# A change to a kernel

A Trainium2 kernel in raw Bass. Each change is traced through the code before it is run; then its result is given, and at the end why.

## The kernel

This version passes the check below. Parts that the changes do not touch are left out, as marked.

~~~python
import concourse.bass as bass
from concourse import mybir
from contextlib import ExitStack
def build_gnn(nc, x, src, dst, etype, wc, wn, bias0, self_w, self_b, rel_w, rel_b, ln1_w, ln1_b, w1, b1, w2, b2,
              ln2_w, ln2_b, out):
    fp32, fp16, i32 = mybir.dt.float32, mybir.dt.float16, mybir.dt.int32
    ALU, ACT, AX = mybir.AluOpType, mybir.ActivationFunctionType, mybir.AxisListType
    N, D = x.shape
    E = src.shape[0]
    R = rel_w.shape[0]
    F = w1.shape[1]
    P = 128
    EPS = 1e-5
    BR = 125
    NB = N // BR
    KD, KF = D // P, F // P
    EP = 125
    EC = E // EP
    assert NB * BR == N and EP * EC == E and R == 4 and D == 512 and F == 1024
# ... lines 20 to 23 left out
    PAIR = 2 * P
    NP = (E + NB * (PAIR - 1)) // PAIR
    T = 2 * NP
    DONE = [NP * (j + 1) // NB for j in range(NB)]
# ... lines 28 to 31 left out
    assert NP <= WIDE and 4 * WIDE <= 512
    SORTS = -(-EC // BATCH)
    ONEHOTS = T // BATCH
    REP = 8
# ... lines 36 to 58 left out
    LISTS_C = NP + 1
# ... lines 60 to 64 left out
    def slots_at(step, after):
        return [j for j in range(NB) if DONE[j] + after == step]
    def halves_at(step):
        return [(j, h) for j in range(NB) for h in range(2 * R) if DONE[j] + HALF + h == step]
    def units_at(step):
        return [(j, m) for j in range(NB) for m in range(R) if DONE[j] + HALF + 2 * m + 2 == step]
    GROUPS = [[0, 1], [2, 3], [4, 5], [6], [7], [8], [9]]
    BASE = [DONE[g[-1]] for g in GROUPS]
    GROUP_OF = {j: (g, a) for g, slots in enumerate(GROUPS) for a, j in enumerate(slots)}
    HALF_C = 6
    RATE = [3 - len(g) for g in GROUPS]
    BEHIND = [7, 7, 7, 7, 3, 3, 3]
    def w1_at(step):
        return [(g, f) for g in range(len(GROUPS)) for f in range(KF)
                if BASE[g] + HALF_C + f // RATE[g] == step]
    def w2_at(step):
        return [(j, f) for g, slots in enumerate(GROUPS) for a, j in enumerate(slots) for f in range(KF)
                if BASE[g] + HALF_C + BEHIND[g] + (a * (KF + 2) + f) // 2 == step]
    def out_at(step):
# ... lines 84 to 89 stand in the diff
    W2_AT = {j: n for n, j in enumerate(W2_ORDER)}
    assert W2_ORDER == list(range(NB))
    SPLIT_C = [2, 6, 10, 14]
    NORM_AT = {("h1", j): j for j in range(NB)}
    for s in range(NP + 40):
        for j in slots_at(s, -1):
            NORM_AT["x1", j] = len(NORM_AT)
        for j in out_at(s):
            NORM_AT["y", j] = len(NORM_AT)
    TRU = {"rank0": 0, "scale_a": 1, "scale_b": 2, "rank1": 3}
    for s in range(NP + TAIL):
        if s == SCALE_C:
            TRU["scale_c"] = len(TRU)
        for j in slots_at(s, TRANS):
# ... lines 104 to 112 stand in the diff
    ctx = ExitStack()
    with ctx:
        def sb(name, shape, dt=fp32):
            return ctx.enter_context(nc.sbuf_tensor(name, shape, dt))
        def ps(name, shape, dt=fp32):
            return ctx.enter_context(nc.psum_tensor(name, shape, dt))
        def sem(name):
            return ctx.enter_context(nc.semaphore(name))
        def words(shape, dt):
            n = 1
            for size in shape[1:]:
                n *= size
            return -(-(n * (2 if dt == fp16 else 4)) // 32) * 8
        def zone(name, *uses):
            got, most = [], 0
            for use in uses:
                with ExitStack() as stack:
                    got += [stack.enter_context(nc.sbuf_tensor(n, s, d)) for n, s, d in use]
                most = max(most, sum(words(s, d) for _, s, d in use))
            sb(name, [P, most])
            return got
        CW = D + 2
        XA = sb("XA", [P, NB, D])
        def rank_scratch(l):
            return [(f"mask{l}", [EP, NB, EC], fp16), (f"seen{l}", [EP, NB, EC], fp16),
                    (f"place{l}", [EP, NB, EC], fp32), ("reach0", [1, NP, NB], fp16)]
        ACC0, mask0, seen0, place0 = zone("zone_acc0", [("ACC0", [P, NB, CW], fp32)], rank_scratch(0)[:3])
        ACC1, H0, raw1, raw2 = zone("zone_acc1", [("ACC1", [P, NB, CW], fp32)], [("H0", [P, NB, D], fp32)],
                                    [("raw1", [P, KD * D], fp32), ("raw2", [P, KD * D], fp32)])
        ACC = [ACC0, ACC1]
        def h1T(j, part):
            return ACC0[:, j, :].bitcast(fp16)[:, part * KD * BR:(part + 1) * KD * BR]
        REL_W, wn_raw, wc_raw, WN_P, p2_rep, W1_P, W2_P = zone(
            "zone_weights", [("REL_W", [P, R, 2, KD, D], fp16)],
# ... lines 147 to 154 stand in the diff
                                    [("GP", [P, 2, 2, KF, 2 * BR], fp16), ("gl", [P, 4, 2 * BR], fp32)])
        WC_P, h1, xT = zone("zone_h1", [("WC_P", [P, 2, KD, D], fp16)],
                                 [("h1", [P, 2, D], fp32)],
                                 [("xT", [P, 2, 2, KD, 2 * BR], fp16)])
        rows = sb("rows", [P, RING, 2 * D], fp16)
        onehot = sb("onehot", [P, 2, BATCH, P], fp16)
        plain, tileh, paid, LN1W, LN1B, LN2W, B2, LN2B, ob, mask1, seen1, place1, reach0 = zone(
            "zone_sort", [("plain", [P, 2, BATCH, PAIR], fp16), ("tileh", [P, BATCH, WIDE], fp16),
# ... lines 163 to 169 stand in the diff
        segf = sb("segf", [EP, EC])
        pay2 = sb("pay2", [EP, 2, EC])
        blk16, p116 = (sb(n, [EP, EC], fp16) for n in ("blk16", "p116"))
        gidx = sb("gidx", [P, 2, T], i32)
        seg_rep = sb("seg_rep", [P, T, REP], fp16)
        mask, seen, place, reach = ([a, b] for a, b in (
            (mask0, mask1), (seen0, seen1), (place0, place1), (reach0, reach1)))
        BIAS = sb("BIAS", [P, D], fp16)
        SEL = sb("SEL", [P, R + 2, BR], fp16)
        b1_sb = sb("b1_sb", [P, KF])
        ln1_sb = sb("ln1_sb", [P, 2, KD])
        junk = sb("junk", [P, KF])
        b1_sum = sb("b1_sum", [P, 1])
        ident = sb("ident", [P, P])
        iota16 = sb("iota16", [P, PAIR], fp16)
        iota_f = sb("iota_f", [P, P])
        index_p = sb("index_p", [P, 1])
        zeros16 = sb("zeros16", [P, 4 * WIDE], fp16)
        ones16 = sb("ones16", [P, P], fp16)
        upper16 = sb("upper16", [P, P], fp16)
        twos = sb("twos", [P, P])
        sel_at = sb("sel_at", [P, 2])
        last = sb("last", [EP, NB + 1], fp16)
        counts16 = sb("counts16", [EP, NB], fp16)
# ... lines 194 to 196 left out
        less, lessn = (sb(n, [P, NB, NB], d) for n, d in (("less", fp16), ("lessn", fp32)))
        key_f = sb("key_f", [1, NP])
        key_row = sb("key_row", [1, 2, NP], i32)
        ids_f = sb("ids_f", [1, 4, NB])
        ids = sb("ids", [1, 4, NB], i32)
# ... lines 202 to 207 left out
        S = s_i[:, 0, :].bitcast(fp32)
        RS = s_i[:, 1, :].bitcast(fp32)
        K = sb("K", [P, 14])
        K_WN, K_WC, K_SELF, K_REL, K_MSG, K_X, K_PRE, K_G, K_OUT, K_BIAS, K_MIN = 0, 1, 2, 3, 7, 8, 9, 10, 11, 12, 13
# ... lines 212 to 217 left out
        inv = sb("inv", [P, NB])
# ... lines 219 to 221 left out
        mm = [ps(f"mm{n}", [P, 512]) for n in range(2)]
# ... lines 223 to 228 left out
        dve_step, act_step = sem("dve_step"), sem("act_step")
        keys_made, placed = sem("keys_made"), sem("placed")
        counts_made = sem("counts_made")
        tr_ready, tr_free = sem("tr_ready"), sem("tr_free")
        mm_ready, mm_free = sem("mm_ready"), sem("mm_free")
# ... lines 234 to 258 left out
        x1_made, xT_high, xT_low = sem("x1_made"), sem("xT_high"), sem("xT_low")
        gelu_made, g_high, g_low = sem("gelu_made"), sem("g_high"), sem("g_low")
        w2_ready, w2_free = sem("w2_ready"), sem("w2_free")
        y_ready = sem("y_ready")
# ... lines 263 to 269 left out
        def _(sp):
            for n, e in enumerate((src, dst, etype)):
                for lo, hi in ((0, 112), (112, EP)):
                    sp.dma_start(edges[lo:hi, n, :], e[lo * EC:hi * EC].rearrange("(p j) -> p j", j=EC)
# ... lines 274 to 279 left out
            sp.dma_start(bias_raw[0:1, :], bias0.rearrange("(o n) -> o n", o=1)).then_inc(small_in, 16)
            sp.dma_start(bias_raw[1:R + 1, :], rel_b[:, :]).then_inc(small_in, 16)
            sp.dma_start(bias_raw[R + 1:R + 2, :], self_b.rearrange("(o n) -> o n", o=1)).then_inc(small_in, 16)
            sp.dma_start(b1_sb[:, :], b1.rearrange("(k p) -> p k", p=P), allow_slow_non_contiguous=True
                         ).then_inc(small_in, 16)
            for n, v in enumerate((ln1_w, ln1_b)):
                sp.dma_start(ln1_sb[:, n, :], v.rearrange("(p k) -> p k", k=KD)).then_inc(small_in, 16)
# ... lines 287 to 298 left out
            for b in range(NB):
# ... lines 300 to 303 left out
                for lo, hi in SPLITS:
                    sp.dma_start(beta_table[b * BR + lo:b * BR + hi, :], beta_out[lo:hi, b % 3, :]
# ... lines 306 to 309 left out
            for j in range(NB):
                sp.wait_ge(keys_made, 1)
                at = sp.value_load(ids[0:1, 0, j:j + 1], min_val=0, max_val=NB - 1)
                for m in range(R):
                    sp.wait_ge(msg_low, R * j + m + 1)
                    for lo, hi in SPLITS:
                        sp.dma_start(message_rows[lo:hi, bass.ds(at, 1), m * 2 * D:(m + 1) * 2 * D],
# ... lines 317 to 327 left out
            for j in range(NB):
                sp.wait_ge(keys_made, 2)
                at = sp.value_load(ids[0:1, 1, j:j + 1], min_val=0, max_val=NB - 1)
                sp.wait_ge(y_ready, j + 1)
                for lo, hi in SPLITS:
                    sp.dma_start(outb[lo:hi, bass.ds(at, 1), :], ob[lo:hi, j % 2, :].unsqueeze(1)
# ... lines 334 to 337 left out
        def _(pool):
# ... lines 339 to 358 left out
            for b in range(NB):
                nc.gpsimd.memset(ACC0[0:BR, b, :], 0.0).then_inc(acc_clear, 1)
            for l in range(2):
# ... lines 362 to 368 left out
                def gather(t):
# ... lines 370 to 372 left out
                    nc.gpsimd.indirect_dma_start(
                        rows[:, n % RING, :], None, tables[l],
                        bass.IndirectOffsetOnAxis(gidx[:, l, t:t + 1], 0)).then_inc(row_in[n % RING], 16)
                for t in range(2 * LEAD):
                    gather(t)
                for i in range(NP + (TAIL, 40)[l]):
                    for t in range(2 * (i + LEAD), min(2 * (i + LEAD) + 2, T)):
                        gather(t)
                    for j in slots_at(i - LAG, -1):
# ... lines 382 to 386 left out
        def _(act):
            steps = [0]
            def done(ins):
                ins.then_inc(act_step, 1)
                steps[0] += 1
                act.wait_ge(act_step, steps[0])
            def square_sum(of, to):
                return nc.scalar.activation(of, of, ACT.Square, accum_out=to)
            def seg_scales(l, n):
# ... lines 396 to 398 left out
                for c in range(min(BY_ACT[l][n], EC - n * BATCH)):
                    col = n * BATCH + c
                    ins = nc.scalar.activation(paid[0:EP, n % 2, c, 1, :], tileh[0:EP, c, :], ACT.Copy,
                                               scale=pay2[:, l, col:col + 1])
                ins.then_inc(paid_2, 1)
            def reps(l):
                act.wait_ge(reps_wanted, l + 1)
                nc.scalar.copy(p1_rep[:, :, :], p116[:, :].unsqueeze(2).to_broadcast([EP, EC, REP])
                               ).then_inc(reps_made, 1)
            def norm_sums(c):
                act.wait_ge(x_in[c], 32)
                for b in range(*XCUT[c]):
                    ins = nc.scalar.activation(H0[0:BR, b, :], XA[0:BR, b, :], ACT.Copy,
# ... lines 412 to 419 left out
            def norm_relu(c):
                act.wait_ge(rstd0, c + 1)
                for b in range(*XCUT[c]):
                    nc.scalar.activation(H0[0:BR, b, :], XA[0:BR, b, :], ACT.Relu, scale=lnsum[0:BR, 3, b:b + 1],
# ... lines 424 to 427 left out
            nc.scalar.activation(squares[:, 0:KD * D], wn_raw[:, :, :].rearrange("p k n -> p (k n)"), ACT.Square,
# ... lines 429 to 432 left out
            nc.scalar.activation(WN_P[:, 0], wn_raw[:, :, :], ACT.Copy, scale=S[:, WN:WN + 1]).then_inc(w_high, 1)
# ... lines 434 to 438 left out
            def h0T_split(b):
                act.wait_ge(h0T_ready, b + 1)
                nc.scalar.activation(h0T[:, 0, b, :], pair[b % 2][:, 0:KD * BR], ACT.Copy, scale=HS
                                     ).then_inc(h0T_high, 1)
            def beta_split(b):
                act.wait_ge(mm_ready, b + 1)
                if b >= 3:
                    act.wait_ge(beta_stored[b % 3], 32 * (b // 3))
                nc.scalar.activation(beta_out[0:BR, b % 3, 0:D], mm[b % 2][0:BR, :], ACT.Copy, scale=TO_TABLE
# ... lines 448 to 452 left out
            for n in range(SORTS):
# ... lines 454 to 462 left out
                if n == SUMS_A[0] + 1:
                    act.wait_ge(wc_in, 16)
                    nc.scalar.activation(squares[:, KD * D:2 * KD * D], wc_raw[:, :, :].rearrange("p k n -> p (k n)"),
                                         ACT.Square, accum_out=tp[:, WC:WC + 1])
                if n == SUMS_A[1] + 1:
                    act.wait_ge(small_in, 16 * 6)
                    act.wait_ge(cleared, 1)
                    nc.scalar.activation(BIAS[0:R + 2, :], bias_raw[:, :], ACT.Square, accum_out=bsq[:, :])
# ... lines 471 to 476 left out
                if n == SCALE_B + 4:
                    act.wait_ge(scales_made, 2)
                    nc.scalar.activation(BIAS[0:R + 2, :], bias_raw[:, :], ACT.Copy, scale=K[0:R + 2, K_BIAS:K_BIAS + 1]
                                         ).then_inc(w_high, 1)
                    nc.scalar.activation(WC_P[:, 0], wc_raw[:, :, :], ACT.Copy, scale=S[:, WC:WC + 1]
                                         ).then_inc(w_high, 1)
            def transposed(j):
                act.wait_ge(tr_ready, TRU["h1", j] + 1)
                act.wait_ge(x_kept, j + 1)
                nc.scalar.activation(h1T(j, 0), tr[:, 0:KD * BR], ACT.Copy, scale=HS).then_inc(hT_high, 1)
            for i in range(NP + TAIL):
                if i in SPLIT_B:
# ... lines 489 to 497 left out
                    to = REL_W[:, q, 0] if q < R else SELF_W[:, 0]
                    nc.scalar.activation(to, raws[RAWS[n]][:, :].rearrange("p (k n) -> p k n", k=KD), ACT.Copy,
                                         scale=S[:, REL + q:REL + q + 1]).then_inc(w_high, 1)
# ... lines 501 to 511 left out
                if 22 <= i < 22 + NB:
                    nc.scalar.activation(ACC1[0:BR, i - 22, :], zeros16[0:BR, 0:1].to_broadcast([BR, CW]), ACT.Copy
                                         ).then_inc(acc_clear, 1)
                for j in slots_at(i, LAG):
# ... lines 516 to 519 left out
                    done(nc.scalar.activation(shift[0:BR, j % 2:j % 2 + 1], negmu[0:BR, j % 2:j % 2 + 1], ACT.Copy,
                                              scale=r))
                    nc.scalar.activation(h1[0:BR, j % 2, :], ACC0[0:BR, j, 0:D], ACT.Relu, scale=r,
                                         bias=shift[0:BR, j % 2:j % 2 + 1]).then_inc(h1_made, 1)
                for j in slots_at(i, TRANS + 1):
                    transposed(j)
                for j, m in units_at(i):
                    u = MMU_B + R * j + m
                    act.wait_ge(mm_ready, u + 1)
                    if j >= 2 and m == 0:
                        act.wait_ge(msg_stored[j % 2], 32 * R * (j // 2))
                    nc.scalar.activation(msg_out[0:BR, j % 2, m, 0:D], mm[u % 2][0:BR, :], ACT.Copy,
                                         scale=K[0:BR, K_REL + m:K_REL + m + 1]).then_inc(msg_high, 1)
                if i in SORT_OF:
# ... lines 534 to 551 stand in the diff
                    raw = raws[0]
                    act.wait_ge(raw_in[0], 16 * (RAW_USE[n] + 1))
                    if q == 0:
                        act.wait_ge(scales_made, 3)
                    h = q % 2
                    if q < 2:
                        to, k = W1_P[:, 0, 2 * h:2 * h + 2], W1C
                        ins = nc.scalar.activation(to, raw[:, :].rearrange("p (k n) -> p k n", k=2), ACT.Copy,
                                                   scale=S[:, k:k + 1])
                    else:
                        to, k = W2_P[:, 0, 4 * h:4 * h + 4], W2C
                        ins = nc.scalar.activation(to, raw[:, :].rearrange("p (k n) -> p k n", k=4), ACT.Copy,
                                                   scale=S[:, k:k + 1])
                    ins.then_inc(w_high, 1)
                for j in slots_at(i, TRANS + 1):
# ... lines 567 to 587 stand in the diff
        def _(dve):
            steps = [0]
            def mark(ins):
                ins.then_inc(dve_step, 1)
                steps[0] += 1
                return steps[0]
            def settle():
                dve.wait_ge(dve_step, steps[0])
            def done(ins):
                mark(ins)
                settle()
            V = nc.vector
            def rank_blocks(l):
                seg, other = edges[:, l, :], edges[:, 1 - l, :]
# ... lines 602 to 608 left out
            def rank_masks(l):
# ... lines 610 to 612 left out
                if l == 0:
                    done(V.tensor_scalar(pay2[:, l, :], segf[:, :], 1.0, None, ALU.add))
                    mark(V.tensor_copy(p2_rep[:, :, :], pay2[:, l, :].unsqueeze(2).to_broadcast([EP, EC, REP])))
# ... lines 616 to 620 left out
            def rank_scan(l):
                done(V.tensor_tensor_scan(seen[l][:, :, :].rearrange("p k j -> p (k j)"),
                                          ones16[0:EP, 0:1].to_broadcast([EP, NB * EC]),
                                          mask[l][:, :, :].rearrange("p k j -> p (k j)"), 0.0, ALU.mult, ALU.add))
                done(V.tensor_copy(last[:, 1:NB + 1], seen[l][:, :, EC - 1]))
                V.tensor_tensor(counts16[:, :], last[:, 1:NB + 1], last[:, 0:NB], ALU.subtract).then_inc(counts_made, 1)
            def rank_order(l):
                dve.wait_ge(tr_ready, TRU[f"rank{l}"] + 1)
                below, total = tr[0:EP, 0:NB], tr[:, NB:2 * NB]
                n, v, at = npairs[:, l, :], order[:, l, :], start[:, l, :]
# ... lines 631 to 635 left out
                done(V.tensor_tensor(less[:, :, :], v.unsqueeze(1).to_broadcast(others),
                                     v.unsqueeze(2).to_broadcast(others), ALU.is_lt))
                done(V.tensor_tensor(lessn[:, :, :], less[:, :, :], n.unsqueeze(1).to_broadcast(others), ALU.mult))
                done(V.tensor_reduce(at, lessn[:, :, :], AX.X, ALU.add))
                done(V.scalar_tensor_tensor(out=place_at[0:EP, l, :], in0=at[0:EP], scalar=float(PAIR), in1=below,
                                            op0=ALU.mult, op1=ALU.add))
                V.sem_inc(tr_free, 1)
                done(V.scalar_tensor_tensor(out=place_at[0:EP, l, :], in0=place_at[0:EP, l, :], scalar=-1.0,
                                            in1=last[:, 0:NB], op0=ALU.add, op1=ALU.subtract))
            def rank_places(l, ks):
                for k in ks:
                    mark(V.scalar_tensor_tensor(out=place[l][:, k, :], in0=seen[l][:, k, :],
                                                scalar=place_at[0:EP, l, k:k + 1], in1=mask[l][:, k, :], op0=ALU.add,
# ... lines 649 to 658 left out
            def rank_rows(l):
                mark(V.tensor_scalar(ib[:, :], ia[:, :], 8, None, ALU.logical_shift_right))
                done(V.tensor_scalar(ia[:, :], ia[:, :], PAIR - 1, None, ALU.bitwise_and))
                mark(V.tensor_copy(row_rep[:, :, :], ia[:, :].unsqueeze(2).to_broadcast([EP, EC, REP])))
            def rank_tiles(l):
                done(V.tensor_copy(tile_rep[:, :, :], ib[:, :].unsqueeze(2).to_broadcast([EP, EC, REP])))
            def rank_keys(l):
                done(V.tensor_reduce(slot[:, l, :], less[:, :, :], AX.X, ALU.add))
                done(V.tensor_tensor(ends[:, l, :], start[:, l, :], npairs[:, l, :], ALU.add))
                done(V.tensor_tensor(reach[l][:, :, :], ends[0:1, l, :].unsqueeze(1).to_broadcast([1, NP, NB]),
                                     iota_f[0:1, 0:NP].unsqueeze(2).to_broadcast([1, NP, NB]), ALU.is_le))
                done(V.tensor_reduce(key_f[:, :], reach[l][:, :, :], AX.X, ALU.add))
                done(V.tensor_scalar(key_row[:, l, :], key_f[:, :], float(NB - 1), None, ALU.min))
            def rank_ids(l):
                done(V.tensor_tensor(less[0:1, :, :], slot[0:1, l, :].unsqueeze(1).to_broadcast([1, NB, NB]),
                                     iota_f[0:1, 0:NB].unsqueeze(2).to_broadcast([1, NB, NB]), ALU.is_equal))
                done(V.tensor_tensor(lessn[0:1, :, :], less[0:1, :, :],
                                     iota_f[0:1, 0:NB].unsqueeze(1).to_broadcast([1, NB, NB]), ALU.mult))
                done(V.tensor_reduce(ids_f[:, l, :], lessn[0:1, :, :], AX.X, ALU.add))
                done(V.tensor_copy(ids[:, l, :], ids_f[:, l, :]))
                if l:
                    done(V.tensor_tensor(lessn[0:1, :, :], less[0:1, :, :],
                                         slot[0:1, 0, :].unsqueeze(1).to_broadcast([1, NB, NB]), ALU.mult))
                    done(V.tensor_reduce(ids_f[:, 2, :], lessn[0:1, :, :], AX.X, ALU.add))
                    done(V.tensor_copy(ids[:, 2, :], ids_f[:, 2, :]))
                V.sem_inc(keys_made, 1)
            def sort_onehots(l, n):
                cols = min(BATCH, EC - n * BATCH)
                c = slice(n * BATCH, n * BATCH + cols)
                b = n % 2
                def wide(rep, width):
                    return rep[:, c, :].unsqueeze(2).to_broadcast([EP, cols, width // REP, REP])
                def numbers(width):
                    return iota16[0:EP, 0:width].rearrange("p (a r) -> p a r", r=REP).unsqueeze(1).to_broadcast(
                        [EP, cols, width // REP, REP])
                def made(t):
                    return t.rearrange("p c (a r) -> p c a r", r=REP)
# ... lines 696 to 699 left out
                tiles = made(tileh[0:EP, 0:cols, :])
                V.tensor_tensor(made(plain[0:EP, b, 0:cols, :]), numbers(PAIR), wide(row_rep, PAIR), ALU.is_equal)
# ... lines 702 to 705 left out
                V.tensor_tensor(tiles, numbers(WIDE), wide(tile_rep, WIDE), ALU.is_equal).then_inc(tile_made, 1)
                dve.wait_ge(tile_made, l * SORTS + n + 1)
                a = BY_ACT[l][n]
                if cols > a:
                    V.tensor_tensor(made(paid[0:EP, b, a:cols, 1, :]), tiles[:, a:], wide(p2_rep, WIDE)[:, a:], ALU.mult)
                V.tensor_tensor(made(paid[0:EP, b, 0:cols, 0, :]), tiles, wide(p1_rep, WIDE), ALU.mult
                                ).then_inc(paid_1, 1)
            def sorted_lists():
                by_pair = perm_ps[:, 0:4 * WIDE].rearrange("p (f h w) -> p h w f", f=2, h=2)
                return by_pair[:, 0, 0:NP, :], by_pair[:, 1, 0:NP, :]
# ... lines 716 to 731 left out
            def seg_reps(l):
                of = pairs_of(pay_i[:, 0, :]) if l else sorted_lists()[1]
                done(V.tensor_scalar(seg_rep[:, :, :].rearrange("p (w f) r -> p w f r", f=2),
                                     of.unsqueeze(3).to_broadcast([P, NP, 2, REP]), -1.0, None, ALU.add))
                V.sem_inc(perm_free, 1)
            def onehots(l, q):
# ... lines 738 to 740 left out
                V.tensor_tensor(onehot[:, n % 2].rearrange("p c (a r) -> p c a r", r=REP),
                                iota16[:, 0:P].rearrange("p (a r) -> p a r", r=REP).unsqueeze(1).to_broadcast(
                                    [P, BATCH, P // REP, REP]),
                                seg_rep[:, q * BATCH:(q + 1) * BATCH, :].unsqueeze(2).to_broadcast(
                                    [P, BATCH, P // REP, REP]), ALU.is_equal).then_inc(onehot_made, 1)
            key_regs = [dve.alloc_register(f"key{u}") for u in range(4)]
            keys = [None] * 4
            def add_pair(l, i):
                if i % 4 == 0:
                    dve.load(key_regs, key_row[0:1, l, i:i + 4])
                    keys[:] = [dve.snap(r, min_val=0, max_val=NB - 1) for r in key_regs]
                n = l * NP + i
                dve.wait_ge(tile_done, 2 * (n + 1))
                dve.wait_ge(added, n)
                a = ACC[l][0:BR, bass.ds(keys[i % 4], 1), 0:D + 1]
                V.tensor_tensor(a, a, pair[n % 2][0:BR, 0:D + 1].unsqueeze(1), ALU.add).then_inc(added, 1)
            id_regs = [dve.alloc_register(f"id{u}") for u in range(2)]
            def block_id(row, j, u):
                dve.load(id_regs[u], ids[0:1, row, j:j + 1])
                return bass.ds(dve.snap(id_regs[u], min_val=0, max_val=NB - 1), 1)
# ... lines 761 to 777 left out
            def const(k):
                return K[:, k:k + 1]
# ... lines 780 to 788 left out
            done(V.tensor_scalar(SEL[:, :, :], iota16[:, 0:R + 2].unsqueeze(2).to_broadcast([P, R + 2, BR]),
# ... lines 790 to 819 left out
            def h0T_low_part(b):
                dve.wait_ge(h0T_high, b + 1)
                V.scalar_tensor_tensor(out=h0T[:, 1, b, :], in0=pair[b % 2][:, 0:KD * BR], scalar=HS,
                                       in1=h0T[:, 0, b, :], op0=ALU.mult, op1=ALU.subtract).then_inc(h0T_low, 1)
            def beta_low_part(b):
                dve.wait_ge(beta_high, b + 1)
                V.scalar_tensor_tensor(out=beta_out[0:BR, b % 3, D:2 * D], in0=mm[b % 2][0:BR, :], scalar=TO_TABLE,
                                       in1=beta_out[0:BR, b % 3, 0:D], op0=ALU.mult, op1=ALU.subtract
# ... lines 828 to 832 left out
            for n in range(SORTS):
# ... lines 834 to 847 left out
                if n == SCALE_B:
                    dve.wait_ge(sums_made, 2)
                    done(V.tensor_scalar(tp[:, SELF:SELF + 1], tp[:, SELF:SELF + 1], float(KD + 1), None, ALU.add))
                    V.scalar_tensor_tensor(out=tp[0:R + 2, WC:W1C], in0=ident[0:R + 2, 0:R + 2], scalar=bsq[:, :],
                                           in1=tp[0:R + 2, WC:W1C], op0=ALU.mult, op1=ALU.add).then_inc(sums_made, 1)
                if n == SCALE_B + 3:
# ... lines 854 to 856 left out
                    mark(V.tensor_scalar(const(K_SELF), RS[:, SELF:SELF + 1], 1.0 / HS, None, ALU.mult))
                    mark(V.tensor_scalar(K[:, K_REL:K_REL + R], RS[:, REL:SELF], const(K_MIN), TO_TABLE, ALU.mult,
# ... lines 859 to 862 left out
                    done(V.tensor_reduce(K[0:R + 2, K_BIAS:K_BIAS + 1], sq6[:, :], AX.X, ALU.add))
                    V.sem_inc(scales_made, 1)
            def add_alpha(b):
                u = MMU_A + b
                dve.wait_ge(mm_ready, u + 1)
                V.scalar_tensor_tensor(out=XA[0:BR, b, :], in0=mm[u % 2][0:BR, :], scalar=K[0:BR, K_WC:K_WC + 1],
                                       in1=XA[0:BR, b, :], op0=ALU.mult, op1=ALU.add).then_inc(mm_free, 1)
            weight_low(3, wc_raw[:, :, :], WC_P[:, 1], WC_P[:, 0], WC).then_inc(w_low, 1)
            lists(0)
            V.scalar_tensor_tensor(out=BIAS[32:32 + R + 2, :], in0=bias_raw[:, :],
                                   scalar=K[0:R + 2, K_BIAS:K_BIAS + 1], in1=BIAS[0:R + 2, :], op0=ALU.mult,
# ... lines 874 to 882 left out
            for i in range(NP + TAIL):
                if i % 4 == 0 and 4 <= i < NP - 4:
# ... lines 885 to 888 left out
                for j in slots_at(i, -1):
                    at = block_id(0, j, 0)
                if i < NP:
                    add_pair(0, i)
                for j in slots_at(i, -1):
                    if j == 0:
                        dve.wait_ge(mm_free, MMU_B)
                    dve.wait_ge(added, DONE[j])
                    done(V.reciprocal(inv[0:BR, j:j + 1], ACC0[0:BR, j, D:D + 1]))
                    done(V.tensor_scalar(inv[0:BR, j:j + 1], inv[0:BR, j:j + 1], K[0:BR, K_WN:K_WN + 1], None,
                                         ALU.mult))
                    a = ACC0[0:BR, j, 0:D]
                    done(V.scalar_tensor_tensor(out=a.unsqueeze(1), in0=a.unsqueeze(1), scalar=inv[0:BR, j:j + 1],
                                                in1=XA[0:BR, at, :], op0=ALU.mult, op1=ALU.add))
# ... lines 903 to 905 left out
                    V.tensor_copy(XA[0:BR, at, :], a.unsqueeze(1)).then_inc(x_kept, 1)
                for q in range(R + 1):
                    if SPLIT_B[q] + 1 == i:
                        to = REL_W[:, q] if q < R else SELF_W[:, :]
                        n = 5 + q
                        weight_low(4 + q, raws[RAWS[n]][:, :].rearrange("p (k n) -> p k n", k=KD), to[:, 1],
# ... lines 912 to 914 left out
                if i == SELF_PLUS:
                    dve.wait_ge(raw_in[RAWS[5 + R]], 16 * (RAW_USE[5 + R] + 1))
                    for k in range(KD):
                        d = raws[RAWS[5 + R]][:, k * D + k * P:k * D + (k + 1) * P]
                        ins = V.tensor_tensor(d, d, ident[:, :], ALU.add)
                        if k == KD - 1:
# ... lines 921 to 960 left out
                for j in slots_at(i, TRANS + 1):
                    dve.wait_ge(hT_high, j + 1)
                    V.scalar_tensor_tensor(out=h1T(j, 1), in0=tr[:, 0:KD * BR], scalar=HS, in1=h1T(j, 0), op0=ALU.mult,
# ... lines 964 to 972 left out
                for j, m in units_at(i):
                    u = MMU_B + R * j + m
                    dve.wait_ge(msg_high, R * j + m + 1)
                    V.scalar_tensor_tensor(out=msg_out[0:BR, j % 2, m, D:2 * D], in0=mm[u % 2][0:BR, :],
                                           scalar=K[0:BR, K_REL + m:K_REL + m + 1],
# ... lines 978 to 980 left out
                    V.sem_inc(mm_free, 1)
# ... lines 982 to 985 left out
            def second_norm(j):
                dve.wait_ge(w2_ready, j + 1)
                done(V.scalar_tensor_tensor(out=xq[0:BR, j % 4, :], in0=perm_ps[0:BR, :],
                                            scalar=K[0:BR, K_OUT:K_OUT + 1], in1=xq[0:BR, j % 4, :], op0=ALU.mult,
                                            op1=ALU.add))
                V.sem_inc(w2_free, 1)
                v = xq[0:BR, j % 4, :]
# ... lines 993 to 995 left out
            def output(j):
                if j >= 2:
                    dve.wait_ge(stored[j % 2], 32 * (j // 2))
                at = block_id(1, j, 1)
                dve.wait_ge(rstd_made, NORM_AT["y", j] + 1)
                settle()
                v = xq[0:BR, j % 4, :]
                V.scalar_tensor_tensor(out=ob[0:BR, j % 2, :].unsqueeze(1), in0=v.unsqueeze(1),
                                       scalar=rstd[0:BR, 2 + j % 2:3 + j % 2], in1=XA[0:BR, at, :], op0=ALU.mult,
                                       op1=ALU.add).then_inc(y_ready, 1)
            for i in range(NP + 40):
                if i % 4 == 0 and 4 <= i < NP - 4:
                    onehots(1, i // 4 + 1)
                for g, f in w1_at(i - 2):
                    u = W1_AT[g, f]
                    nodes = len(GROUPS[g]) * BR
                    dve.wait_ge(g_high, u + 1)
# ... lines 1013 to 1020 stand in the diff
                    dve.wait_ge(added, NP + DONE[j])
                    done(V.tensor_scalar(inv[0:BR, j:j + 1], ACC1[0:BR, j, D:D + 1], 1.0, None, ALU.max))
                    done(V.reciprocal(inv[0:BR, j:j + 1], inv[0:BR, j:j + 1]))
# ... lines 1024 to 1034 stand in the diff
                for j in slots_at(i, LAG):
                    v = xq[0:BR, j % 4, :]
                    dve.wait_ge(rstd_made, NORM_AT["x1", j] + 1)
                    settle()
                    V.scalar_tensor_tensor(out=v, in0=v, scalar=rstd[0:BR, j % 2:j % 2 + 1], in1=LN1B[0:BR, :],
                                           op0=ALU.mult, op1=ALU.add).then_inc(x1_made, 1)
                for q in range(4):
                    if SPLIT_C[q] + 1 == i:
                        n = 14 + q
                        h = q % 2
                        k, of, col = ((2, W1_P, W1C), (4, W2_P, W2C))[q // 2]
                        weight_low(9 + q, raws[0][:, :].rearrange("p (k n) -> p k n", k=k),
                                   of[:, 1, k * h:k * h + k], of[:, 0, k * h:k * h + k], col).then_inc(w_low, 1)
                        dve.wait_ge(w_low, 9 + q)
                        V.sem_inc(raw_free[0], 1)
                for j in slots_at(i, TRANS + 1):
                    g, a = GROUP_OF[j]
                    dve.wait_ge(xT_high, j + 1)
                    V.scalar_tensor_tensor(out=xT[:, g % 2, 1, :, a * BR:(a + 1) * BR],
                                           in0=tr[:, 0:KD * BR].rearrange("p (k n) -> p k n", k=KD),
# ... lines 1055 to 1058 left out
                    done(V.tensor_tensor(xq[0:BR, j % 4, :], xq[0:BR, j % 4, :], B2[0:BR, :], ALU.add))
                    old = XA[0:BR, block_id(1, j, 1), :]
                    mark(V.tensor_tensor(old, old, LN2B[0:BR, :].unsqueeze(1), ALU.add))
# ... lines 1062 to 1066 left out
        def _(pe):
# ... lines 1068 to 1072 left out
            def mm_bank(u):
                if u >= 2:
                    pe.wait_ge(mm_free, u - 1)
                return mm[u % 2]
            def rank_totals(l):
                pe.wait_ge(counts_made, l + 1)
                bank = tr_bank(f"rank{l}")
                mul(bank[0:EP, 0:NB], upper16[0:EP, 0:EP], counts16[:, :], start=True, stop=True)
                mul(bank[:, NB:2 * NB], ones16[0:EP, :], counts16[:, :], start=True, stop=True).then_inc(tr_ready, 1)
            def scale_sums(a, b, name, made):
                pe.wait_ge(sums_made, made)
                bank = tr_bank(name)
                mul(bank[:, 32:32 + b - a], twos[:, :], tp[:, a:b], start=True, stop=True).then_inc(tr_ready, 1)
            def whole_bank(first):
                return mul(perm_ps[:, 0:4 * WIDE], zeros16[:, 0:P], zeros16[:, :], start=first, stop=not first)
            def sort_columns(l, n):
# ... lines 1089 to 1095 left out
                for c in range(min(BATCH, EC - n * BATCH)):
                    col = n * BATCH + c
                    for half in range(2):
                        ins = mul(perm_ps[:, half * 2 * WIDE:(half + 1) * 2 * WIDE],
                                  plain[0:EP, n % 2, c, half * P:(half + 1) * P],
                                  paid[0:EP, n % 2, c, :, :].rearrange("p h t -> p (h t)"), start=False, stop=False)
# ... lines 1102 to 1104 left out
            def three_terms(bank, left, right, ks, first, last_):
                for k in ks:
                    high, low = left(0, k), left(1, k)
                    ins = mul(bank, high, right(0, k), start=(first and k == ks[0]), stop=False)
                    mul(bank, high, right(1, k), start=False, stop=False)
                    ins = mul(bank, low, right(0, k), start=False, stop=(last_ and k == ks[-1]))
                return ins
            def of_h1(j):
                return lambda part, k: h1T(j, part)[:, k * BR:(k + 1) * BR]
            def of_h0(b):
                return lambda part, k: h0T[:, part, b, k * BR:(k + 1) * BR]
# ... lines 1116 to 1118 left out
            for n in range(SORTS):
                sort_columns(0, n)
                for b in range(NB):
                    if TR_IN[b] == n:
# ... lines 1123 to 1125 left out
                        for k in range(KD):
# ... lines 1127 to 1129 left out
                    if BETA_IN[b] == n:
# ... lines 1131 to 1134 left out
                        three_terms(mm[b % 2][0:BR, :], of_h0(b), lambda part, k: WN_P[:, part, k, :], range(KD), True,
                                    True).then_inc(mm_ready, 1)
# ... lines 1137 to 1140 left out
            pe.sem_inc(mm_free, NB)
            def gather_pair(l, i):
                n = l * NP + i
# ... lines 1144 to 1146 left out
                bank = pair[n % 2][0:BR, :]
                for half in range(2):
# ... lines 1149 to 1151 left out
                    mul(bank[:, 0:D], ones_of, rows[:, t % RING, 0:D], start=(half == 0), stop=False)
                    mul(bank[:, 0:D], ones_of, rows[:, t % RING, D:2 * D], start=False, stop=(half == 1))
                    mul(bank[:, D:D + 1], ones_of, ones16[:, 0:1], start=(half == 0), stop=(half == 1)
                        ).then_inc(tile_done, 1)
            def alpha(b):
                pe.wait_ge(w_low, 2)
                u = MMU_A + b
                bank = mm_bank(u)[0:BR, :]
                three_terms(bank, of_h0(b), lambda part, k: WC_P[:, part, k, :], range(KD), True, False)
                if b == 0:
                    pe.wait_ge(w_low, 3)
                mul(bank, SEL[:, 0, :], BIAS[:, :], start=False, stop=True).then_inc(mm_ready, 1)
            for b in range(EARLY):
                alpha(b)
            for i in range(NP + TAIL):
                if i < NP:
# ... lines 1168 to 1175 left out
                for j in slots_at(i, TRANS):
                    pe.wait_ge(h1_made, j + 1)
                    bank = tr_bank(("h1", j))
                    for k in range(KD):
                        ins = nc.tensor.transpose(bank[:, k * BR:(k + 1) * BR], h1[0:BR, j % 2, k * P:(k + 1) * P],
                                                  ident[0:BR, 0:BR])
                    ins.then_inc(tr_ready, 1)
                for j, h in halves_at(i):
                    m, part = divmod(h, 2)
                    u = MMU_B + R * j + m
                    if h == 0:
                        pe.wait_ge(hT_low, j + 1)
                    if part == 0:
                        bank = mm_bank(u)
                        if j == 0:
                            pe.wait_ge(w_low, 4 + m)
                    bank = mm[u % 2][0:BR, :]
                    right = lambda part_, k, m=m: REL_W[:, m, part_, k, :]
                    three_terms(bank, of_h1(j), right, [0, 1] if part == 0 else [2, 3], part == 0, False)
                    if part == 1:
# ... lines 1196 to 1214 stand in the diff
                    pe.wait_ge(x1_made, j + 1)
                    bank = tr_bank(("x1", j))
                    for k in range(KD):
                        ins = nc.tensor.transpose(bank[:, k * BR:(k + 1) * BR], xq[0:BR, j % 4, k * P:(k + 1) * P],
# ... lines 1219 to 1225 stand in the diff
                        if g == 0:
                            pe.wait_ge(w_low, 10)
                    bank = mm_bank(u)[:, 0:nodes]
                    for k in range(KD):
                        high, low = (W1_P[:, part, k, f * P:(f + 1) * P] for part in range(2))
                        xh, xl = (xT[:, g % 2, part, k, 0:nodes] for part in range(2))
                        mul(bank, high, xh, start=(k == 0), stop=False)
                        mul(bank, high, xl, start=False, stop=False)
                        ins = mul(bank, low, xh, start=False, stop=(k == KD - 1))
                    ins.then_inc(mm_ready, 1)
                for j, f in w2_at(i):
                    g, a = GROUP_OF[j]
                    if f == 0:
# ... lines 1239 to 1243 left out
                    if a == 0:
                        pe.wait_ge(g_low, W1_AT[g, f] + 1)
                    high, low = (GP[:, g % 2, part, f, a * BR:(a + 1) * BR] for part in range(2))
                    bank = perm_ps[0:BR, :]
                    mul(bank, high, W2_P[:, 0, f, :], start=(f == 0), stop=False)
                    mul(bank, high, W2_P[:, 1, f, :], start=False, stop=False)
                    ins = mul(bank, low, W2_P[:, 0, f, :], start=False, stop=(f == KF - 1))
                    if f == KF - 1:
# ... lines 1252 to 1271 left out
~~~

## The check

Each version is built for the chip and then run in the instruction-level simulator with its race detector on. The run must end, and the outputs must be finite and agree with the reference within bounds. A version can fail by a data race, a semaphore race, a deadlock, NaN or inf, wrong values, a read of memory that it has not written, or a refusal by the build. The simulator fills memory that was never written with NaN and refuses most reads of bytes that still belong to an earlier tile.

## Change 1, to the kernel above

~~~diff
--- before.py
+++ after.py
@@ -84,6 +84,15 @@
         return [j for j, f in w2_at(step - 1) if f == KF - 1]
     def last_at(step):
         return out_at(step - 1 - LAG)
+    MMU_A, MMU_B, MMU_S = NB, 2 * NB, 2 * NB + NB * R
+    MMU_AT = {}
+    SELF_IN = [DONE[j] - 5 for j in range(NB)]
+    for s in range(NP + 40):
+        for j in range(NB):
+            if SELF_IN[j] == s:
+                MMU_AT["self", j] = MMU_S + len(MMU_AT)
+        for u in w1_at(s):
+            MMU_AT[u] = MMU_S + len(MMU_AT)
     W2_ORDER = [j for s in range(NP + 40) for j, f in w2_at(s) if f == KF - 1]
     W1_ORDER = [u for s in range(NP + 40) for u in w1_at(s)]
     W1_AT = {u: n for n, u in enumerate(W1_ORDER)}
@@ -104,9 +113,6 @@
             TRU["h1", j] = len(TRU)
     for j in range(NB):
         TRU["x1", j] = len(TRU)
-    MMU_A, MMU_B, MMU_S, MMU_C = NB, 2 * NB, 2 * NB + NB * R, 2 * NB + NB * (R + 1)
-    AHEAD = 3
-    SELF_IN = [j - AHEAD for j in range(NB)]
     beta_table = nc.dram_tensor("beta_table", [N, 2 * D], fp16, kind="Internal").ap()
     message_table = nc.dram_tensor("message_table", [N, R * 2 * D], fp16, kind="Internal").ap()
     tables = [beta_table, message_table.rearrange("n (r d) -> (n r) d", r=R)]
@@ -147,8 +153,8 @@
             [("wn_raw", [P, KD, D], fp32), ("wc_raw", [P, KD, D], fp32), ("WN_P", [P, 2, KD, D], fp16),
              ("p2_rep", [EP, EC, REP], fp16)],
             [("W1_P", [P, 2, KD, F], fp16), ("W2_P", [P, 2, KF, D], fp16)])
-        SELF_W, beta_out, bias_raw, xq = zone("zone_self", [("SELF_W", [P, 2, KD, D], fp16)],
-                                    [("beta_out", [P, 3, 2 * D], fp16), ("bias_raw", [R + 2, D], fp32)], [("xq", [P, 4, D], fp32)])
+        SELF_W, beta_out, bias_raw = zone("zone_self", [("SELF_W", [P, 2, KD, D], fp16)],
+                                    [("beta_out", [P, 3, 2 * D], fp16), ("bias_raw", [R + 2, D], fp32)])
         raws = [sb("raw", [P, KD * D]), raw1, raw2]
         h0T, msg_out, GP, gl = zone("zone_h0T", [("h0T", [P, 2, NB, KD * BR], fp16)],
                                     [("msg_out", [P, 2, R, 2 * D], fp16)],
@@ -163,7 +169,8 @@
                           ("paid", [P, 2, BATCH, 2, WIDE], fp16)],
             [("LN1W", [P, D], fp32), ("LN1B", [P, D], fp32), ("LN2W", [P, D], fp32), ("B2", [P, D], fp32),
              ("LN2B", [P, D], fp32), ("ob", [P, 2, D], fp32)], rank_scratch(1))
-        row_rep, tile_rep, p1_rep = (sb(n, [EP, EC, REP], fp16) for n in ("row_rep", "tile_rep", "p1_rep"))
+        row_rep, tile_rep, p1_rep, xq = zone("zone_reps", [(n, [EP, EC, REP], fp16) for n in (
+            "row_rep", "tile_rep", "p1_rep")], [("xq", [P, 4, D], fp32)])
         edges, pay_i, reach1 = zone("zone_edges", [("edges", [EP, 3, EC], i32)], [("pay_i", [P, 3, T], i32)],
                                     [("reach1", [1, NP, NB], fp16)])
         ia, ib = (sb(n, [EP, EC], i32) for n in ("ia", "ib"))
@@ -534,18 +541,15 @@
                     seg_scales(1, SORT_OF[i])
             act.wait_ge(mm_free, MMU_S)
             def self_sum(j):
-                u = MMU_S + j
+                u = MMU_AT["self", j]
                 act.wait_ge(mm_ready, u + 1)
-                nc.scalar.activation(ACC0[0:BR, j, 0:D], mm[u % 2][0:BR, :], ACT.Copy, scale=K[0:BR, K_SELF:K_SELF + 1]
+                if j >= 4:
+                    act.wait_ge(y_ready, j - 3)
+                nc.scalar.activation(xq[0:BR, j % 4, :], mm[u % 2][0:BR, :], ACT.Copy, scale=K[0:BR, K_SELF:K_SELF + 1]
                                      ).then_inc(self_made, 1)
                 act.wait_ge(self_made, j + 1)
                 act.sem_inc(mm_free, 1)
-            for j in range(AHEAD):
-                self_sum(j)
             for i in range(NP + 40):
-                for j in range(AHEAD, NB):
-                    if SELF_IN[j] == i:
-                        self_sum(j)
                 if i in SPLIT_C:
                     q = SPLIT_C.index(i)
                     n = 14 + q
@@ -567,21 +571,24 @@
                     g, a = GROUP_OF[j]
                     act.wait_ge(tr_ready, TRU["x1", j] + 1)
                     if g >= 2 and a == 0:
-                        act.wait_ge(mm_ready, MMU_C + W1_AT[g - 2, KF - 1] + 1)
+                        act.wait_ge(mm_ready, MMU_AT[g - 2, KF - 1] + 1)
                     nc.scalar.activation(xT[:, g % 2, 0, :, a * BR:(a + 1) * BR],
                                          tr[:, 0:KD * BR].rearrange("p (k n) -> p k n", k=KD), ACT.Copy,
                                          scale=K[:, K_X:K_X + 1]).then_inc(xT_high, 1)
+                for j in range(NB):
+                    if SELF_IN[j] == i - 1:
+                        self_sum(j)
                 for g, f in w1_at(i - 1):
                     u = W1_AT[g, f]
                     nodes = len(GROUPS[g]) * BR
-                    act.wait_ge(mm_ready, MMU_C + u + 1)
+                    act.wait_ge(mm_ready, MMU_AT[g, f] + 1)
                     if u >= 4:
                         act.wait_ge(g_low, u - 3)
-                    nc.scalar.activation(gl[:, u % 4, 0:nodes], mm[u % 2][:, 0:nodes], ACT.Gelu,
+                    nc.scalar.activation(gl[:, u % 4, 0:nodes], mm[MMU_AT[g, f] % 2][:, 0:nodes], ACT.Gelu,
                                          scale=K[:, K_PRE:K_PRE + 1], bias=b1_sb[:, f:f + 1]).then_inc(mm_free, 1)
                     if g >= 2 and f == 0:
                         act.wait_ge(w2_ready, GROUPS[g - 2][-1] + 1)
-                    act.wait_ge(mm_free, MMU_C + u + 1)
+                    act.wait_ge(mm_free, MMU_AT[g, f] + 1)
                     nc.scalar.activation(GP[:, g % 2, 0, f, 0:nodes], gl[:, u % 4, 0:nodes], ACT.Copy,
                                          scale=K[:, K_G:K_G + 1]).then_inc(g_high, 1)
         @block.vector
@@ -1013,8 +1020,6 @@
                     V.scalar_tensor_tensor(out=GP[:, g % 2, 1, f, 0:nodes], in0=gl[:, u % 4, 0:nodes],
                                            scalar=const(K_G), in1=GP[:, g % 2, 0, f, 0:nodes], op0=ALU.mult,
                                            op1=ALU.subtract).then_inc(g_low, 1)
-                for j in slots_at(i, -1):
-                    at = block_id(2, j, 0)
                 if i < NP:
                     add_pair(1, i)
                 for j in slots_at(i, -1):
@@ -1024,11 +1029,9 @@
                     done(V.tensor_scalar(inv[0:BR, j:j + 1], inv[0:BR, j:j + 1], K[0:BR, K_MSG:K_MSG + 1], None,
                                          ALU.mult))
                     v = xq[0:BR, j % 4, :]
-                    if j == 0:
-                        dve.wait_ge(self_made, NB)
-                    done(V.scalar_tensor_tensor(out=v.unsqueeze(1), in0=ACC1[0:BR, j, 0:D].unsqueeze(1),
-                                                scalar=inv[0:BR, j:j + 1], in1=ACC0[0:BR, at, 0:D], op0=ALU.mult,
-                                                op1=ALU.add))
+                    dve.wait_ge(self_made, j + 1)
+                    done(V.scalar_tensor_tensor(out=v, in0=ACC1[0:BR, j, 0:D], scalar=inv[0:BR, j:j + 1], in1=v,
+                                                op0=ALU.mult, op1=ALU.add))
                     moments(v, j % 2)
                     mark(V.scalar_tensor_tensor(out=v, in0=v, scalar=mv[0:BR, j % 2, 0:1], in1=LN1W[0:BR, :],
                                                 op0=ALU.subtract, op1=ALU.mult))
@@ -1196,19 +1199,22 @@
                         mul(bank, SEL[:, m + 1, :], BIAS[:, :], start=False, stop=True).then_inc(mm_ready, 1)
                 if i - 3 in SORT_OF:
                     sort_columns(1, SORT_OF[i - 3])
+            id_reg = pe.alloc_register("self_id")
             def self_unit(j):
                 if j == 0:
                     pe.wait_ge(w_low, 4 + R)
-                u = MMU_S + j
+                u = MMU_AT["self", j]
+                pe.wait_ge(keys_made, 2)
+                pe.load([id_reg], ids[0:1, 2, j:j + 1])
+                at = bass.ds(pe.snap(id_reg, min_val=0, max_val=NB - 1), 1)
                 bank = mm_bank(u)[0:BR, :]
-                three_terms(bank, of_h1(j), lambda part, k: SELF_W[:, part, k, :], range(KD), True, False)
+                left = lambda part, k: ACC0[:, at, :].bitcast(fp16)[:, :, part * KD * BR + k * BR:part * KD * BR + (k + 1) * BR]
+                three_terms(bank, left, lambda part, k: SELF_W[:, part, k, :], range(KD), True, False)
                 mul(bank, SEL[:, R + 1, :], BIAS[:, :], start=False, stop=True).then_inc(mm_ready, 1)
-            for j in range(AHEAD):
-                self_unit(j)
             for i in range(NP + 40):
                 if i < NP:
                     gather_pair(1, i)
-                for j in range(AHEAD, NB):
+                for j in range(NB):
                     if SELF_IN[j] == i:
                         self_unit(j)
                 for j in slots_at(i, TRANS):
@@ -1219,7 +1225,7 @@
                                                   ident[0:BR, 0:BR])
                     ins.then_inc(tr_ready, 1)
                 for g, f in w1_at(i):
-                    u = MMU_C + W1_AT[g, f]
+                    u = MMU_AT[g, f]
                     nodes = len(GROUPS[g]) * BR
                     if f == 0:
                         pe.wait_ge(xT_low, GROUPS[g][-1] + 1)
~~~

### Trace

1. The diff, hunk by hunk.
 - `MMU_AT` numbers self units and w1 units jointly from `MMU_S`; `SELF_IN = DONE[j] - 5`.
 - `MMU_C`, `AHEAD` and the old `SELF_IN` go.
 - `xq` leaves `zone_self`.
 - `xq` joins `row_rep`, `tile_rep`, `p1_rep` in `zone_reps`.
 - ACT `self_sum` writes `xq[j % 4]` instead of `ACC0[j]`, with a new wait on `y_ready`; the three early calls go.
 - ACT's w1 part uses `MMU_AT` for `mm_ready`, `mm_free` and the bank; self sums move after the xT copy.
 - DVE drops `block_id(2, j, 0)`, waits `self_made, j + 1`, and adds onto `v` in place.
 - PE loads `ids[0:1, 2, j]` into a register and takes a dynamic slot of ACC0 as stationary operand.
 - PE's w1 uses `MMU_AT`.

2. Numbering. PE at step i runs `self_unit` for `SELF_IN[j] == i`, then `w1_at(i)`. The table is filled in the same order per s, so PE's issue order equals the numbers. ACT at step i runs self for `SELF_IN[j] == i - 1`, then `w1_at(i - 1)`, the same order. Keys `("self", j)` and `(g, f)` cannot collide. NB is 10 and R is 4, so MMU_S = 20 + 40 = 60.

3. Is every self unit issued? E is not printed, so NP is not fixed here; `DONE[0] - 5` is non-negative only if NP is at least 50. The key loads of `i:i + 4` suggest NP divisible by 4. For illustration, NP = 88 gives DONE 8, 17, 26, 35, 44, 52, 61, 70, 79, 88 and SELF_IN 3, 12, 21, 30, 39, 47, 56, 65, 74, 83, all inside the loop. The old reuse of four xq slots also presses for a large NP (step 6). The printed lines show no missed unit, though the constant itself stays unseen.

4. Banks. First trip: self 0 is u = 60, bank `mm[0]`; `mm_bank(60)` waits mm_free ≥ 59. ACT waits mm_ready ≥ 61, copies, waits `self_made, 1`, then raises mm_free to 61. A w1 unit with number u frees by the Gelu's own increment, and ACT then waits `MMU_AT[g, f] + 1`. After `act.wait_ge(mm_free, MMU_S)` only ACT increments mm_free, one at a time, so each value has one meaning. The Gelu reads `mm[MMU_AT[g, f] % 2]`, and PE wrote `mm[u % 2]` with the same u. `gl[u % 4]` and its g_low wait keep W1_AT, consistently with DVE. The bank question closes without a conflict.

5. xT reuse: `act.wait_ge(mm_ready, MMU_AT[g - 2, KF - 1] + 1)` requires the last w1 unit of group g−2 to have completed. Matmuls complete in program order by the Trainium skill's page on TensorE, so the high and low readers are both done.

6. xq slot reuse. Could ACT overwrite a slot still in use? For j ≥ 4 it waits `y_ready, j - 3`, which is raised by `output(j - 4)`, the final reader. The PE transposes of that slot came before via tr_ready, xT_high and DVE's B2 addition. Could that wait deadlock? With NP = 88, j = 4 is copied at ACT step 40; slot 0's last w2 is at step 17 + 6 + 7 + 3 = 33, out at 34, output at 35 + LAG. The tightest is j = 6: ACT step 57 against 35 + 13 + 3 = 51, out 52, output at 53 + LAG. Since w1 starts six steps after DONE and the transpose follows LAG, LAG is about 3 at most, giving DVE step 56. That step needs PE and ACT work of step 56 or earlier. For j = 9, ACT step 84 against 52 + 13 + 8 = 73, output 75 + LAG. No cycle appears; LAG itself is unprinted.

7. Does PE at one step need ACT in a way that loops? In single-slot groups two w1 units share a step. Group 3 runs at 67 to 70, group 4 at 76 to 79, group 5 at 85 to 88; the self steps 74 and 83 miss them. Self 7 at step 65 meets one unit of group 2. Even a third unit would only wait for ACT's next step, whose xT input comes from transposes PE issued before w1.

8. xq over the rep tables. Who reads `row_rep`, `tile_rep`, `p1_rep` last? `sort_onehots(1, n)` on DVE, ending in paid_1. PE consumes the paid tiles in `sort_columns(1, ...)` in the first loop, before any self unit; its waits are left out, but it reads `paid`, whose final increment on DVE is paid_1. VectorE is strict FIFO by the Trainium skill's PSUM page, so the earlier readers finish first. The chain then goes PE, mm_ready, ACT's write into xq. ACT's own p1_rep copy precedes too. All four slots get their first xq write from `self_sum(0..3)` before any reader. Space: xq is 8192 bytes; the old zone_self maximum was already 8192 through SELF_W, so only the zone_reps excess is added, a few hundred bytes at EC = 160.

9. SELF_W now stays live through the second loop: nothing else in zone_self is written after it, since beta_out and bias_raw belong to the first phase. This is what moving xq secures.

10. ACC0. The left operand reads slots chosen at run time. Their writers are `transposed(j)` and the low part; PE waited `hT_low, j + 1` for every j in `halves_at`, so all ten slots are complete. No one overwrites ACC0 in the second loop once the old copy is gone. Index span: part·500 + k·125 + 125 reaches 1000 of 1028 fp16 elements. The id row 2 is the slot map DVE used before, so right rows are taken. `keys_made ≥ 2` comes after `done(... ids[:, 2, :])`, so the register load is ordered. DVE makes these ids without waiting on the second PE loop, as its printed second loop holds no such call and needs the keys from its first step.

11. Removed waits. `self_made, NB` at j == 0 gave way to a per-slot wait before `v` is read; the old ACC0 read is gone. W1_P writing over REL_W at ACT step 2 is covered by `mm_free, MMU_S`: every message unit is consumed by then.

12. Legality of the new operand. The stationary operand is `[128, 1, 125]` fp16 in SBUF, partition in dim 0, step 1, register-held offset, bitcast after the dynamic slice. Matmul free size 125 suits output rows 125, and a row pitch of 2056 bytes is aligned. The Trainium skill does not say that a stationary operand may not have a register offset. The body of `mul` is left out, so this is the residual build risk.

13. Weighing: counters, banks, slot lifetimes and ids all close. The riskiest new access is ACT's early write of `xq[j % 4]`, closed by `act.wait_ge(y_ready, j - 3)`; next is the dynamic ACC0 operand, closed by `pe.wait_ge(keys_made, 2)` and hT_low. The forecast is a pass, with small doubts about the builder and unseen constants.

Verdict before the run: it passes the check (chance of passing: 77 in 100).

### Result

The version passed the check. It also gave the right result on a Trainium2 chip.

## Why change 1 passed

A near version failed with a data race:

~~~text
RaceCondition: Single-core race (core 0)
READ(SELF_W) without proper synchronization with prior op WRITE(xq) which is DVE instruction #642, but this READ is only synchronized with DVE instructions through #641.
Prior Instruction I-5828 : DVE TensorScalarPtr wait:S[dve_step]>=231 out=[dt.float32@xq_set:[[2048, 125], [1, 512]]] in=[dt.float32@xq_set:[[2048, 125], [1, 512]], dt.float32@norms_sb_set+4:[[16, 125], [1, 1]], dt.float32@LN1B_set:[[512, 125], [1, 512]]] op0=AluOpType.mult reverse0=False op1=AluOpType.add reverse1=False apply_transpose=False is_tensor_scalar_addr=False is_scalar_tensor_tensor=True is_tensor_tensor_scan=False negate_second_output=False  update:S[x1_made]++1
[cut]
~~~

From that version to this one:

~~~diff
--- before.py
+++ after.py
@@ -154,6 +154,6 @@
              ("p2_rep", [EP, EC, REP], fp16)],
             [("W1_P", [P, 2, KD, F], fp16), ("W2_P", [P, 2, KF, D], fp16)])
-        SELF_W, beta_out, bias_raw, xq = zone("zone_self", [("SELF_W", [P, 2, KD, D], fp16)],
-                                    [("beta_out", [P, 3, 2 * D], fp16), ("bias_raw", [R + 2, D], fp32)], [("xq", [P, 4, D], fp32)])
+        SELF_W, beta_out, bias_raw = zone("zone_self", [("SELF_W", [P, 2, KD, D], fp16)],
+                                    [("beta_out", [P, 3, 2 * D], fp16), ("bias_raw", [R + 2, D], fp32)])
         raws = [sb("raw", [P, KD * D]), raw1, raw2]
         h0T, msg_out, GP, gl = zone("zone_h0T", [("h0T", [P, 2, NB, KD * BR], fp16)],
@@ -170,5 +170,6 @@
             [("LN1W", [P, D], fp32), ("LN1B", [P, D], fp32), ("LN2W", [P, D], fp32), ("B2", [P, D], fp32),
              ("LN2B", [P, D], fp32), ("ob", [P, 2, D], fp32)], rank_scratch(1))
-        row_rep, tile_rep, p1_rep = (sb(n, [EP, EC, REP], fp16) for n in ("row_rep", "tile_rep", "p1_rep"))
+        row_rep, tile_rep, p1_rep, xq = zone("zone_reps", [(n, [EP, EC, REP], fp16) for n in (
+            "row_rep", "tile_rep", "p1_rep")], [("xq", [P, 4, D], fp32)])
         edges, pay_i, reach1 = zone("zone_edges", [("edges", [EP, 3, EC], i32)], [("pay_i", [P, 3, T], i32)],
                                     [("reach1", [1, NP, NB], fp16)])
@@ -550,7 +551,4 @@
                 act.sem_inc(mm_free, 1)
             for i in range(NP + 40):
-                for j in range(NB):
-                    if SELF_IN[j] == i:
-                        self_sum(j)
                 if i in SPLIT_C:
                     q = SPLIT_C.index(i)
@@ -578,4 +576,7 @@
                                          tr[:, 0:KD * BR].rearrange("p (k n) -> p k n", k=KD), ACT.Copy,
                                          scale=K[:, K_X:K_X + 1]).then_inc(xT_high, 1)
+                for j in range(NB):
+                    if SELF_IN[j] == i - 1:
+                        self_sum(j)
                 for g, f in w1_at(i - 1):
                     u = W1_AT[g, f]
~~~

The easiest place to break is the lifetime of `SELF_W`. `self_unit(j)` now runs at `DONE[j] - 5`, through most of the second loop, and each unit reads all of `SELF_W[:, part, k, :]`. Meanwhile `xq` is written from the first `self_sum` on.

The near version kept `xq` as another use of `zone_self`, so both names had the same 8192 bytes per partition. Its message names READ(SELF_W) against WRITE(xq), DVE #642, whose `LN1B_set` operand and `x1_made` update identify the LayerNorm result. The reader is likely a matmul of a later `self_unit`; its line is cut. Slot 0 of `xq` is 2048 bytes, which are the high parts of `SELF_W` for k = 0 and 1, so the overlap destroys weights still needed.

The passing version puts `xq` into `zone_reps` over `row_rep`, `tile_rep` and `p1_rep`. Their printed readers end with the second sort, whose `paid` tiles PE multiplies before any `self_unit`.

In the kernel before the change the shared zone was safe: `dve.wait_ge(self_made, NB)` at j == 0 held the first `xq` write until all ten self units had been read out. The change removes that wait. The deciding rule, that names in different uses of one `zone` can share bytes and then need disjoint lifetimes, comes from the code; the message confirms it.

The trace in hindsight. The forecast was right. Step 9 decided it: `SELF_W` "stays live through the second loop" and moving `xq` secures this, the very pair of the near message. Step 8 supplies the other half, the end of the rep tables' use. Step 8 rested on left-out waits in `sort_columns`; steps 3 and 6 used NP = 88 and an unprinted `LAG`; step 10 leaned on left-out lines for the ids; step 12 left the body of `mul` open. The pass settles, for the simulator, that the dynamic `ACC0` operand builds, that no wait deadlocks and that the space suffices. The chip run, reported separately, gave the right result with that register-offset stationary operand.

To carry over. When work is moved later in a kernel whose buffers share a zone, check each operand it reads against every other name in that zone, and check whether a removed wait was what kept their lifetimes apart.
